# A change to a kernel

A Trainium2 kernel in Tile. Each change is traced through the code before it is run; then its result is given, and at the end why.

## The inputs

The reference program's inputs, by name, type and shape:

~~~text
x: float32 [8, 512, 256]
ctx_1024: float32 [8, 64, 256]
mask_BxSxS2_ik1: int32 [8, 512, 64]
L0_attn_W_q: float32 [256, 256]
L0_attn_W_k: float32 [256, 256]
L0_attn_W_v: float32 [256, 256]
L0_attn_W_o: float32 [256, 256]
L0_attn_W_down_kv: float32 [256, 64]
L0_attn_W_up_k: float32 [64, 256]
L0_attn_W_up_v: float32 [64, 256]
L0_ffn_W_exp: float32 [256, 1024]
L0_ffn_b_exp: float32 [1024]
L0_ffn_up_weights: float32 [10, 512, 2, 2]
L0_ffn_up_bias: float32 [1024]
L0_ffn_down_weights: float32 [10, 512, 2, 2]
L0_ffn_W_con: float32 [1024, 256]
L0_ffn_b_con: float32 [256]
L0_ffn_down_bias: float32 [256]
L1_attn_wq: float32 [1024, 256]
L1_attn_w_kv_down: float32 [128, 256]
L1_attn_w_k_up: float32 [1024, 128]
L1_attn_w_v_up: float32 [1024, 128]
L1_attn_wo: float32 [256, 1024]
L1_xattn_Wq1: float32 [256, 512]
L1_xattn_Wk1: float32 [256, 512]
L1_xattn_Wv1: float32 [256, 512]
L1_xattn_Wk2: float32 [256, 512]
L1_xattn_Wv2: float32 [256, 512]
L1_xattn_Wo: float32 [512, 256]
L1_xattn_bo: float32 [256]
L1_ffn_gamma: float32 [256]
L1_ffn_beta: float32 [256]
L1_ffn_router_w: float32 [8, 256]
L1_ffn_W1: float32 [8, 256, 1024]
L1_ffn_W2: float32 [8, 1024, 256]
~~~

## The kernel

This version passes the check below. Parts that the changes do not touch are left out, as marked.

~~~python
from contextlib import ExitStack, contextmanager
from functools import partial
import numpy as np
import concourse.bass as bass
import concourse.tile as tile
from concourse import mybir
from concourse._compat import with_exitstack
from concourse.masks import make_identity
F32 = mybir.dt.float32
I32 = mybir.dt.int32
AF = mybir.ActivationFunctionType
ALU = mybir.AluOpType
AX = mybir.AxisListType
PSUM = bass.MemoryType.PSUM
P = 128
S = 512
D = 256
S2 = 64
NT = S // P
KC = D // P
NEG = -1.0e30
LN_EPS = 1e-5
SLOT = 2048
BLK = 256
def _pipeline(units, stages, later=None, pieces=1):
    units = list(units)
    for step in range(len(units) + len(stages) - 1):
        for k, stage in enumerate(stages):
            if 0 <= step - k < len(units):
                stage(*units[step - k])
        for _ in range(pieces):
            if later:
                later.pop(0)()
    while later:
        later.pop(0)()
@with_exitstack
def decoder_kernel(ctx: ExitStack, tc: tile.TileContext, a: dict, out: bass.AP):
    nc = tc.nc
    NB = a["x"].shape[0]
    NE = a["mo_w1"].shape[0]
    REGION = NB * S
    NBLK = 2 * REGION // BLK + NE - 1
    ROW = D + NE + 1
    pe, act, dve, pool, sp = nc.tensor, nc.scalar, nc.vector, nc.gpsimd, nc.sync
    const = ctx.enter_context(tc.tile_pool(name="const", bufs=1))
    ring = ctx.enter_context(tc.tile_pool(name="ring", bufs=8))
    work = ctx.enter_context(tc.tile_pool(name="work", bufs=2))
    pp = {}
    @contextmanager
    def psum(name, s, t, o):
        with (
            tc.tile_pool(name=f"ps_s{name}", bufs=s, space=PSUM) as pp["s"],
            tc.tile_pool(name=f"ps_t{name}", bufs=t, space=PSUM) as pp["t"],
            tc.tile_pool(name=f"ps_o{name}", bufs=o, space=PSUM) as pp["o"],
        ):
            yield
    def phase(name):
        return tc.tile_pool(name=name, bufs=2, side="right", reuse_waits="tile")
    def slot(name):
        return ring.tile([P, SLOT], F32, tag="slot", name=name)
    def s_tile(name):
        return pp["s"].tile([P, 2, 512], F32, tag="s", name=name)
    def t_tile(name):
        return pp["t"].tile([P, 4, P], F32, tag="t", name=name)
    def o_tile(name):
        return pp["o"].tile([P, 512], F32, tag="o", name=name)
    n_evac = [0]
    def evac(dst, src):
        n_evac[0] += 1
        if n_evac[0] % 2:
            dve.tensor_copy(dst, src)
        else:
            act.copy(dst, src)
    ident = const.tile([P, P], F32, name="ident")
    make_identity(nc, ident)
    mhalf = const.tile([P, NT], F32, name="mhalf")
    pool.memset(mhalf, -0.5)
    one = const.tile([1, 1], F32, name="one")
    pool.memset(one, 1.0)
    row16 = const.tile([P, 4], F32, name="row16")
# ... lines 81 to 84 left out
    aug = const.tile([P, 1], F32, name="aug")
    dve.tensor_reduce(aug, row16, AX.X, ALU.add)
    noaug = const.tile([P, 1], F32, name="noaug")
    dve.tensor_scalar(noaug, aug, -1.0, 1.0, ALU.mult, ALU.add)
    xs = [const.tile([P, NT, D], F32, name=f"x{b}") for b in range(NB)]
    def load_x(b):
        sp.dma_start(out=xs[b], in_=a["x"][b].rearrange("(i p) d -> p i d", p=P))
    load_x(0)
    def rows(w):
        return w.rearrange("(c p) n -> p c n", p=P)
    w0 = slot("w0")
# ... lines 96 to 104 left out
    wo0 = const.tile([P, KC, D], F32, name="wo0")
    decay = slot("decay").rearrange("p (i n) -> p i n", i=NT)
    sp.dma_start(out=wkT, in_=rows(a["l0_wkT"]))
    sp.dma_start(out=wvT, in_=rows(a["l0_wvT"]))
    sp.dma_start(out=wdown, in_=rows(a["l0_wdown"]))
    sp.dma_start(out=wq0, in_=rows(a["l0_wq"]))
    sp.dma_start(out=wupk, in_=a["l0_wupk"])
    sp.dma_start(out=wupv, in_=a["l0_wupv"])
    sp.dma_start(out=fall, in_=a["decay"][0].partition_broadcast(P))
    sp.dma_start(out=rise, in_=a["decay"][S - 1].partition_broadcast(P))
# ... lines 115 to 117 left out
    sp.dma_start(out=decay, in_=a["decay"].rearrange("(i p) n -> p i n", p=P))
    sp.dma_start(out=wo0, in_=rows(a["l0_wo"]))
    for b in range(1, NB):
        load_x(b)
    wup = slot("wup").rearrange("p (c n) -> p c n", c=KC)
    wdnT = slot("wdnT").rearrange("p (c n) -> p c n", c=KC)
    sp.dma_start(out=wup, in_=rows(a["ff_wexp"]))
    sp.dma_start(out=wdnT, in_=rows(a["ff_wconT"]))
    upb = const.tile([P, 8], F32, name="upb")
    sp.dma_start(out=upb, in_=a["ff_upb"].rearrange("(c p) -> p c", p=P))
    dnb = const.tile([P, D], F32, name="dnb")
    dnb2 = work.tile([P, D], F32, tag="r", name="dnb2", bufs=1)
    sp.dma_start(out=dnb, in_=a["ff_bcon"].partition_broadcast(P))
    sp.dma_start(out=dnb2, in_=a["ff_dbias"].partition_broadcast(P))
    pool.tensor_tensor(dnb, dnb, dnb2, ALU.add)
    bo1 = const.tile([P, D], F32, name="bo1")
    sp.dma_start(out=bo1, in_=a["xa_bo"].partition_broadcast(P))
    ctxT = const.tile([P, KC, NB * S2], F32, name="ctxT")
    sp.dma_start(out=ctxT, in_=rows(a["ctxT"]))
    small = const.tile([P, 16], F32, name="small")
    sp.dma_start(out=small, in_=a["small"])
    hmask, rev = small[:, 0:8], small[:, 8:16]
    def transposed(dst, src, width=D):
        for c in range(width // P):
            t = t_tile("tT")
            for i in range(NT):
                pe.transpose(t[:, i, :], src[:, i, c * P : (c + 1) * P], ident)
            evac(dst[:, c, :], t.rearrange("p i n -> p (i n)"))
    def x_transposed(b):
        xT = work.tile([P, KC, S], F32, tag="xT", name="xT")
        transposed(xT, xs[b])
        return xT
    def normed(dst, r, on_act=False):
        st = work.tile([P, NT, 6], F32, tag="st", name="st")
        mv = work.tile([P, NT, 2], F32, tag="mv", name="mv")
        ve = work.tile([P, NT], F32, tag="ve", name="ve")
        rs = work.tile([P, NT], F32, tag="rs", name="rs")
# ... lines 155 to 168 left out
    def r_tile():
        return work.tile([P, NT, D], F32, tag="r", name="r", bufs=1)
# ... lines 171 to 192 left out
    def p_tile(n=S, bufs=3):
        return ph.tile([P, 2, n], F32, tag="p", name="p", bufs=bufs)
    def pt_tile():
        return ph.tile([P, 2, NT, P], F32, tag="pt", name="pt")
    def col(name, n):
        return work.tile([P, n], F32, tag=name, name=name, bufs=4)
# ... lines 199 to 219 left out
    def probs_transposed(p, pt, n):
        for j in range(2):
            t = t_tile("tP")
            for k in range(n):
                pe.transpose(t[:, k, :], p[:, j, k * P : (k + 1) * P], ident)
            evac(pt[:, j, 0:n, :], t[:, 0:n, :])
    def butterfly_ops(bfly, bias_row, ahead=4):
        def in_turn(*operands):
            tc.keep_in_program_order(pool.tensor_tensor(*operands))
        def coef(name, k, at, rows_):
            w = bfly.tile([P, 512], F32, tag="coef", name="coef", bufs=ahead + 1)
            sp.dma_start(out=w[0:rows_], in_=a[name][k, at].partition_broadcast(rows_))
            return w
        def stage(name, k, ys, cross):
# ... lines 234 to 236 left out
            for y, rows_, n in ys:
                v = y.rearrange("p c (k two s) -> p c k two s", two=2, s=stride)
                va, vb = [[v[:, c, :, j, :] for c in range(n)] for j in range(2)]
                def temp(name):
                    t = bfly.tile([P, KC, 512], F32, tag=name, name=name, bufs=1)
                    return [t[0:rows_, c].rearrange("p (k s) -> p k s", s=stride) for c in range(n)]
                def scaled_by(dst, src, w, rows_=rows_):
                    in_turn(dst, src, w[0:rows_].rearrange("p (k s) -> p k s", s=stride), ALU.mult)
# ... lines 245 to 251 left out
        def stages():
            row = bias_row.unsqueeze(1)
            for k in range(10):
                yield from stage("ff_upw", k, ((wup, P, KC), (row, 1, 1)), (1, 2))
            for k in reversed(range(10)):
                yield from stage("ff_dnw", k, ((wdnT, P, KC),), (2, 1))
# ... lines 258 to 272 left out
    def qk_tiles():
        q = ph.tile([P, S], F32, tag="q", name="q")
        k = ph.tile([P, S], F32, tag="k", name="k")
        return q, k
    def l0_prepare(b):
        def turn(c):
            if c == 0:
                live["xT", b] = work.tile([P, KC, S], F32, tag="xT", name="xT")
            t = t_tile("tT")
            for i in range(NT):
                pe.transpose(t[:, i, :], xs[b][:, i, c * P : (c + 1) * P], ident)
            act.copy(live["xT", b][:, c, :], t.rearrange("p i n -> p (i n)"))
        def latent():
            xT = live["xT", b]
            latT = work.tile([P, S], F32, tag="lat", name="lat")
            o = t_tile("o_lat").rearrange("p i n -> p (i n)")
            for k in range(KC):
                pe.matmul(o[0:64, :], lhsT=wlat[:, k, :], rhs=xT[:, k, :], start=(k == 0), stop=(k == KC - 1))
            act.copy(latT[0:64, :], o[0:64, :])
            live["lat", b] = latT
        def values():
# ... lines 294 to 308 left out
            live["att", b] = work.tile([P, NT, D], F32, tag="att", name="att")
        return [partial(turn, 0), partial(turn, 1), latent, values]
    def l0_project(b, g):
        xT, latT = live["xT", b], live["lat", b]
        q, k = qk_tiles()
        s = s_tile("s_qk")
        for c in range(KC):
            pe.matmul(s[:, 0, :], lhsT=wq0[:, c, g * P : (g + 1) * P], rhs=xT[:, c, :], start=(c == 0), stop=(c == KC - 1))
        pe.matmul(s[:, 1, :], lhsT=wupk[:, g * P : (g + 1) * P], rhs=latT[0:64, :], start=True, stop=True)
        act.copy(q, s[:, 0, :])
        act.activation(k, s[:, 1, :], AF.Identity, bias=aug)
        live["qk", b, g] = q, k
        live["mx", b, g] = col("mx", 16).rearrange("p (i j) -> p i j", i=NT)
        live["diag", b, g] = diags[g % 2]
    def l0_maxima(b, g, i):
        q, k = live["qk", b, g]
        mx = live["mx", b, g]
        for pair in range(2):
            s = s_tile("s_sc")
            for j in range(2):
                h = 32 * (2 * pair + j)
                pe.matmul(
                    s[:, j, :], lhsT=q[h : h + 32, i * P : (i + 1) * P], rhs=k[h : h + 32, :], start=True, stop=True
                )
            for j in range(2):
                h = 2 * pair + j
                dve.tensor_tensor_reduce(
                    out=scored[:, h, :],
                    in0=s[:, j, :],
                    in1=decay[:, i, :],
                    scale=1.0,
                    scalar=-3.0e38,
                    op0=ALU.mult,
                    op1=ALU.max,
                    accum_out=mx[:, i, h : h + 1],
                )
        dve.tensor_tensor(
            live["diag", b, g][:, i],
            scored[:, :, i * P : (i + 1) * P],
            mx[:, i, :].unsqueeze(2).to_broadcast([P, 4, P]),
            ALU.subtract,
        )
    def l0_shift(b, g):
        q, k = live.pop(("qk", b, g))
        mx = live.pop(("mx", b, g))
        dve.tensor_reduce(
            mneg.rearrange("p i (j r) -> p i j r", r=32)[:, :, :, 16], mx.unsqueeze(3), AX.X, ALU.max, negate=True
        )
        t = t_tile("tM")
        for i in range(NT):
            pe.transpose(t[:, i, :], mneg[:, i, :], ident)
        dve.tensor_tensor(q, q, t.rearrange("p i n -> p (i n)"), ALU.add)
        made = []
        for name, x, tab in (("kr", k, rise), ("kf", k, fall), ("qf", q, fall), ("qr", q, rise)):
            t = ph.tile([P, S], F32, tag=name, name=name)
            pool.tensor_tensor(t, x, tab, ALU.mult)
            made.append(t)
        live["st", b, g] = made
    def l0_probs(b, g, kt):
        kr, kf, qf, qr = live["st", b, g]
        diag = live["diag", b, g]
        keys = slice(kt * P, (kt + 1) * P)
        s2 = [s_tile("s_st") for _ in range(2)]
        heads = [(s2[h // 2][:, h % 2, :], h, slice(32 * h, 32 * h + 32)) for h in range(4)]
        if kt > 0:
            for s, h, r in heads:
                pe.matmul(s[:, 0 : kt * P], lhsT=kf[r, keys], rhs=qr[r, 0 : kt * P], start=True, stop=True)
        if kt < NT - 1:
            for s, h, r in heads:
                pe.matmul(s[:, (kt + 1) * P : S], lhsT=kr[r, keys], rhs=qf[r, (kt + 1) * P : S], start=True, stop=True)
        for s, h, r in heads:
            pe.transpose(s[:, keys], diag[:, kt, h, :], ident)
        pts = []
        for s in s2:
            pt = ph.tile([P, 2, S], F32, tag="pt", name="pt", bufs=3)
            act.activation(pt, s, AF.Exp, scale=1.0 / 16.0)
            pts.append(pt)
        live["pt", b, g, kt] = pts
    def l0_values(b, g, kt):
        pts = live.pop(("pt", b, g, kt))
        if kt == 0:
            live["o", b, g] = o_tile("o_pv")
        v, o = vaug[b % 2], live["o", b, g]
        for h in range(4):
            n = (4 * g + h) * 17
            pe.matmul(
                o[32 * h : 32 * h + 32, :],
                lhsT=v[:, kt, n : n + 32],
                rhs=pts[h // 2][:, h % 2, :],
                start=(kt == 0),
                stop=(kt == NT - 1),
            )
        if kt == NT - 1:
            oT = ph.tile([P, S], F32, tag="oT", name="oT", bufs=1)
            act.copy(oT, live.pop(("o", b, g)))
            live["oT", b, g] = oT
            del live["st", b, g], live["diag", b, g]
    def l0_finish(b, g):
        oT, att = live.pop(("oT", b, g)), live["att", b]
        t = t_tile("tO")
        for i in range(NT):
            pe.transpose(t[:, i, :], oT[:, i * P : (i + 1) * P], ident)
        t = t.rearrange("p i (h n) -> p i h n", n=32)
        rsum = col("rsum", 16).rearrange("p (i h) -> p i h", i=NT)
        dve.reciprocal(rsum, t[:, :, :, 16])
        dve.tensor_tensor(
            att[:, :, g * 64 : (g + 1) * 64].rearrange("p i (h n) -> p i h n", h=4),
            t[:, :, :, 0:16],
            rsum.unsqueeze(3).to_broadcast([P, NT, 4, 16]),
            ALU.mult,
        )
    def l0_output(b):
        aT = ph.tile([P, KC, S], F32, tag="aT", name="aT", bufs=1)
        r = r_tile()
        def turn(c):
            t = t_tile("tT")
            for i in range(NT):
                pe.transpose(t[:, i, :], live["att", b][:, i, c * P : (c + 1) * P], ident)
            act.copy(aT[:, c, :], t.rearrange("p i n -> p (i n)"))
        def product(i2):
            o = t_tile("o_out").rearrange("p (j i) n -> p j (i n)", j=2)
            for j in range(2):
                i = 2 * i2 + j
                for c in range(KC):
                    pe.matmul(
                        o[:, j, :], lhsT=aT[:, c, i * P : (i + 1) * P], rhs=wo0[:, c, :], start=(c == 0), stop=(c == KC - 1)
                    )
            dve.tensor_tensor(r[:, 2 * i2 : 2 * i2 + 2, :], o, xs[b][:, 2 * i2 : 2 * i2 + 2, :], ALU.add)
            if i2 == 1:
                normed(xs[b], r, on_act=True)
        return [partial(turn, 0), partial(turn, 1), partial(product, 0), partial(product, 1)]
    with tc.tile_pool(name="bfly", bufs=1, side="right") as bfly, phase("l0_self") as ph, psum("a", 3, 1, 1):
        vaug = [ph.tile([P, NT, 288], F32, name=f"vaug{n}", bufs=1) for n in range(2)]
        mneg = ph.tile([P, NT, P], F32, name="mneg", bufs=1)
        pool.memset(mneg, 0.0)
        for n in range(2):
            pool.memset(vaug[n], 1.0)
        scored = slot("scored").rearrange("p (h n) -> p h n", h=4)
        diags = [slot(f"diag{i}").rearrange("p (i h n) -> p i h n", i=NT, h=4) for i in range(2)]
        dve.tensor_tensor(wkT, wkT, wvT, ALU.add)
        o = o_tile("o_wlat")
        for c in range(KC):
            for k in range(KC):
                pe.matmul(
                    o[:, c * 64 : (c + 1) * 64],
                    lhsT=wkT[:, k, c * P : (c + 1) * P],
                    rhs=wdown[:, k, :],
                    start=(k == 0),
                    stop=(k == KC - 1),
                )
        dve.tensor_copy(wlat.rearrange("p c n -> p (c n)"), o[:, 0 : KC * 64])
        bias_row = bfly.tile([1, 1024], F32, name="bias_row")
        sp.dma_start(out=bias_row, in_=a["ff_bexp"].rearrange("(o n) -> o n", o=1))
        butterfly = butterfly_ops(bfly, bias_row)
        units = [(b, g) for b in range(NB) for g in range(4)]
        later = []
        for piece in l0_prepare(0):
            piece()
        for u in units[:2]:
            l0_project(*u)
        for u in units[:2]:
            for i in range(NT):
                l0_maxima(*u, i)
            if u == units[0]:
                l0_shift(*u)
        for n, (b, g) in enumerate(units):
            ahead2 = units[n + 2] if n + 2 < len(units) else None
            if g == 0 and b + 1 < NB:
                later.extend(l0_prepare(b + 1))
            for kt in range(NT):
                if kt == 0 and ahead2:
                    l0_project(*ahead2)
                l0_probs(b, g, kt)
                if kt:
                    if ahead2:
                        l0_maxima(*ahead2, kt)
                    l0_values(b, g, kt - 1)
                else:
                    if n:
                        l0_values(*units[n - 1], NT - 1)
                    if ahead2:
                        l0_maxima(*ahead2, kt)
                if kt == 1 and n + 1 < len(units):
                    l0_shift(*units[n + 1])
                if kt == 2 and n:
                    l0_finish(*units[n - 1])
                    if g == 0:
                        later.extend(l0_output(b - 1))
                if later:
                    later.pop(0)()
                for _ in range(3 - kt % 2):
                    next(butterfly, None)
        l0_values(*units[-1], NT - 1)
        l0_finish(*units[-1])
        later.extend(l0_output(NB - 1))
        for piece in later:
            piece()
        for _ in butterfly:
            pass
        o = o_tile("o_bias")
        for f in range(8):
            pe.matmul(o[:, f : f + 1], lhsT=bias_row[0:1, f * P : (f + 1) * P], rhs=one, start=True, stop=True)
        dve.tensor_tensor(upb, o[:, 0:8], upb, ALU.add)
    ctx.enter_context(psum("b", 2, 2, 2))
    wqT = slot("wqT").rearrange("p (c n) -> p c n", c=KC)
    wqTp = slot("wqTp").rearrange("p (c n) -> p c n", c=KC)
    kd_ku = slot("kd_ku")
    wkdT = kd_ku[:, 0:256].rearrange("p (c n) -> p c n", c=KC)
    wkuT = kd_ku[:, 256:1280]
    kp_vu = slot("kp_vu")
    wkuTp, wvuT = kp_vu[:, 0:1024], kp_vu[:, 1024:2048]
    woT1 = slot("woT1").rearrange("p (c n) -> p c n", c=8)
    tabs = slot("tabs")
    cs = tabs[:, 0:1024].rearrange("p (t n) -> p t n", t=2)
    causal = tabs[:, 1024:1536]
    sp.dma_start(out=wqT, in_=rows(a["at_wqT"]))
    sp.dma_start(out=wkdT, in_=rows(a["at_wkdT"]))
    sp.dma_start(out=wkuT, in_=a["at_wkuT"])
    sp.dma_start(out=wvuT, in_=a["at_wvuT"])
    sp.dma_start(out=cs, in_=a["rope"].rearrange("t p n -> p t n"))
    sp.dma_start(out=causal, in_=a["causal"])
    sp.dma_start(out=woT1, in_=rows(a["at_woT"]))
    def nothing(*_):
        pass
    def l0x_pre(b, i):
        if i:
            return
        xT = x_transposed(b)
        bd = ph.tile([P, KC, 8, S2], F32, tag="bd", name="bd")
        for c in range(KC):
            pool.tensor_tensor(
                bd[:, c],
                ctxT[:, c, b * S2 : (b + 1) * S2].unsqueeze(1).to_broadcast([P, 8, S2]),
                hmask.unsqueeze(2).to_broadcast([P, 8, S2]),
                ALU.mult,
            )
        mi = ph.tile([P, NT, S2], I32, tag="mi", name="mi")
        sp.dma_start(out=mi, in_=a["mask"][b].rearrange("(i p) k -> p i k", p=P))
        bias = ph.tile([P, NT, S2], F32, tag="bias", name="bias")
        dve.tensor_scalar(bias, mi, 1.0, 1.0e9, ALU.subtract, ALU.mult)
        live["xT", b], live["bd", b], live["bias", b] = xT, bd, bias
    def l0x_scores(b, i):
        xT, bd, bias = live["xT", b], live["bd", b], live["bias", b]
        s = s_tile("s_xs")
        for c in range(KC):
            pe.matmul(
                s[:, c, :],
                lhsT=xT[:, c, i * P : (i + 1) * P],
                rhs=bd[:, c].rearrange("p h k -> p (h k)"),
                start=True,
                stop=True,
            )
        p = p_tile().rearrange("p j n -> p (j n)")[:, 0:1024].rearrange("p (h k) -> p h k", h=16)
        mx, sums = col("mx16", 16), col("sums16", 16)
        dve.scalar_tensor_tensor(
            p,
            s.rearrange("p c (h k) -> p (c h) k", k=S2),
            0.25,
            bias[:, i, :].unsqueeze(1).to_broadcast([P, 16, S2]),
            ALU.mult,
            ALU.add,
        )
        dve.tensor_reduce(mx, p, AX.X, ALU.max)
        dve.tensor_tensor(p, p, mx.unsqueeze(2).to_broadcast([P, 16, S2]), ALU.subtract)
        act.activation(p, p, AF.Exp)
        dve.tensor_reduce(sums, p, AX.X, ALU.add)
        live["p", b, i] = p, sums
    def l0x_transposes(b, i):
        p, sums = live.pop(("p", b, i))
        pf = p.rearrange("p h k -> p (h k)")
        pt = pt_tile().rearrange("p j k n -> p (j k) n")
        for c in range(2):
            t = t_tile("tP")
            for h in range(4):
                pe.transpose(t[:, h, :], pf[:, (4 * c + h) * P : (4 * c + h + 1) * P], ident)
            evac(pt[:, 4 * c : 4 * c + 4, :], t)
        live["pt", b, i] = pt, sums
    def l0x_values(b, i):
        pt, sums = live.pop(("pt", b, i))
        o = o_tile("o_xpv")
        for h in range(8):
            pe.matmul(o[:, h * 32 : (h + 1) * 32], lhsT=pt[:, h, :], rhs=v2[:, b, h, :], start=True, stop=True)
        rsum = col("rsum16", 16)
        dve.reciprocal(rsum, sums)
        if i == 0:
            live["r", b] = ph.tile([P, NT, D], F32, tag="rx", name="rx", bufs=1)
        r = live["r", b]
        dve.tensor_tensor(
            r[:, i, :].rearrange("p (h n) -> p h n", h=16),
            o[:, 0:D].rearrange("p (h n) -> p h n", h=16),
            rsum.unsqueeze(2).to_broadcast([P, 16, 16]),
            ALU.mult,
        )
        pool.tensor_tensor(r[:, i, :], r[:, i, :], xs[b][:, i, :], ALU.add)
        if i == NT - 1:
            normed(xs[b], r)
            behind.extend(([nothing] if b == 0 else []) + [nothing] + ffn(b))
    behind = []
    def half_swapped(dst, src):
        d = dst.rearrange("p (h two n) -> p h two n", two=2, n=32)
        s = src.rearrange("p (h two n) -> p h two n", two=2, n=32)
        for j in range(2):
            pool.tensor_copy(d[:, :, j, :], s[:, :, 1 - j, :])
    for c in range(KC):
        half_swapped(wqTp[:, c, :], wqT[:, c, :])
    half_swapped(wkuTp, wkuT)
    def big_tile(name, bufs=1):
        return ph.tile([P, 8, S], F32, tag="big", name=name, bufs=bufs)
    def ffn(b):
        def start():
            live["xT", b] = x_transposed(b)
        def up(f2):
            xT = live["xT", b]
            s = s_tile("s_h")
            for j in range(2):
                f = 2 * f2 + j
                for c in range(KC):
                    pe.matmul(
                        s[:, j, :],
                        lhsT=wup[:, c, f * P : (f + 1) * P],
                        rhs=xT[:, c, :],
                        start=(c == 0),
                        stop=(c == KC - 1),
                    )
            g = ph.tile([P, 2, S], F32, tag="g", name="g", bufs=6)
            for j in range(2):
                f = 2 * f2 + j
                act.activation(g[:, j, :], s[:, j, :], AF.Gelu, bias=upb[:, f : f + 1])
            live["g", b, f2] = g
        def down(i2):
            if i2 == 0:
                xb = work.tile([P, NT, D], F32, tag="att", name="xb")
                pool.tensor_tensor(xb, xs[b], dnb.unsqueeze(1).to_broadcast([P, NT, D]), ALU.add)
                live["down", b] = xb, r_tile()
            xb, r = live["down", b]
            o = o_tile("o_out").rearrange("p (i n) -> p i n", i=2)
            for j in range(2):
                i = 2 * i2 + j
                for f in range(8):
                    pe.matmul(
                        o[:, j, :],
                        lhsT=live["g", b, f // 2][:, f % 2, i * P : (i + 1) * P],
                        rhs=wdn[:, f, :],
                        start=(f == 0),
                        stop=(f == 7),
                    )
            dve.tensor_tensor(r[:, 2 * i2 : 2 * i2 + 2, :], o, xb[:, 2 * i2 : 2 * i2 + 2, :], ALU.add)
            if i2 == NT // 2 - 1:
                normed(xs[b], r)
        return [start] + [partial(up, f2) for f2 in range(4)] + [partial(down, i2) for i2 in range(2)]
    with phase("l0_context_ffn") as ph:
        v2 = ph.tile([P, NB, 8, 32], F32, tag="v2", name="v2", bufs=1)
        pool.memset(v2, 0.0)
        for b in range(NB):
            for j in range(2):
                sp.dma_start(
                    out=v2[64 * j : 64 * (j + 1), b, :, 16 * j : 16 * (j + 1)],
                    in_=a["ctx"][b * S2 : (b + 1) * S2, :].rearrange("k (h two n) -> k h two n", two=2, n=16)[:, :, j, :],
                )
        wdn = ph.tile([P, 8, D], F32, tag="wdn", name="wdn", bufs=1)
        for f in range(0, 8, 2):
            t = t_tile("tW")
            for j in range(4):
                pe.transpose(t[:, j, :], wdnT[:, j % 2, (f + j // 2) * P : (f + j // 2 + 1) * P], ident)
            evac(wdn[:, f : f + 2, :].rearrange("p f n -> p (f n)"), t.rearrange("p j n -> p (j n)"))
        _pipeline(
            [(b, i) for b in range(NB) for i in range(NT)],
            [l0x_pre, l0x_scores, l0x_transposes, l0x_values],
            behind,
            pieces=2,
        )
    def big_tile(name, bufs=1):
        return ph.tile([P, 8, S], F32, tag="big", name=name, bufs=bufs)
    dram = ctx.enter_context(tc.tile_pool(name="dram", bufs=1, space=bass.MemoryType.DRAM))
    rows_in = dram.tile([NE * REGION, ROW], F32, name="rows_in")
    total = dram.tile([NB * S + P, D], F32, name="total")
    keep = ctx.enter_context(tc.tile_pool(name="routing", bufs=1))
    inumbers = keep.tile([P, NB * NT + NE], I32, name="inumbers")
    numbers = keep.tile([P, NB * NT + NE], F32, name="numbers")
    tokens_at = keep.tile([P, NB * NT + 1], F32, name="tokens_at")
    pool.iota(inumbers[:, 0 : NB * NT + 1], pattern=[[P, NB * NT + 1]], base=0, channel_multiplier=1)
    dve.tensor_copy(tokens_at, inumbers[:, 0 : NB * NT + 1])
    zero = keep.tile([P, ROW], F32, name="zero")
    pool.memset(zero, 0.0)
    dve.tensor_copy(zero[:, D + NE : D + NE + 1], tokens_at[:, NB * NT : NB * NT + 1])
    fills = rows_in.rearrange("(n r p) d -> n p r d", p=P, r=NT)
    for n in range(NE * REGION // (NT * P)):
        sp.dma_start(out=fills[n], in_=zero.unsqueeze(1).to_broadcast([P, NT, ROW]))
    def roped(dst, s):
        ab = ph.tile([P, 2, S], F32, tag="rope", name="rope")
        dve.tensor_tensor(ab, s, cs, ALU.mult)
        pool.tensor_tensor(dst, ab[:, 0, :], ab[:, 1, :], ALU.add)
    def l1_pre(b, c, i):
        if i:
            return
        if c == 0:
            xT = x_transposed(b)
            latT = work.tile([P, S], F32, tag="lat", name="lat")
            o = o_tile("o_lat")
            for k in range(KC):
                pe.matmul(o, lhsT=wkdT[:, k, :], rhs=xT[:, k, :], start=(k == 0), stop=(k == KC - 1))
            evac(latT, o)
            live["xT", b], live["lat", b] = xT, latT
        xT, latT = live["xT", b], live["lat", b]
        cols = slice(c * P, (c + 1) * P)
        q, k = qk_tiles()
        s = s_tile("s_q")
        for j, w in enumerate((wqT, wqTp)):
            for kc in range(KC):
                pe.matmul(s[:, j, :], lhsT=w[:, kc, cols], rhs=xT[:, kc, :], start=(kc == 0), stop=(kc == KC - 1))
        roped(q, s)
        s = s_tile("s_k")
        for j, w in enumerate((wkuT, wkuTp)):
            pe.matmul(s[:, j, :], lhsT=w[:, cols], rhs=latT, start=True, stop=True)
        roped(k, s)
        t = t_tile("t_v")
        for j in range(NT):
            pe.matmul(t[:, j, :], lhsT=latT[:, j * P : (j + 1) * P], rhs=wvuT[:, cols], start=True, stop=True)
        v = ph.tile([P, NT, P], F32, tag="vc", name="vc")
        act.copy(v, t)
        live["qkv", b, c] = q, k, v
    def scaled(p, sums, n):
        rsum = col("rsum", 4)
        dve.reciprocal(rsum[:, 0:2], sums[:, 0:2])
        for j in range(2):
            dve.tensor_scalar(p[:, j, 0:n], p[:, j, 0:n], rsum[:, j : j + 1], None, ALU.mult)
    put_off = []
    def l1_scores(b, c, i):
        q, k, _ = live["qkv", b, c]
        n = (i + 1) * P
        s = s_tile("s_sc")
        for j in range(2):
            h = 64 * j
            pe.matmul(
                s[:, j, 0:n], lhsT=q[h : h + 64, i * P : (i + 1) * P], rhs=k[h : h + 64, 0:n], start=True, stop=True
            )
        p = p_tile(bufs=4)
        sums = col("sums", 4)
        masked_softmax(s, p, causal[:, S - n : S], n, 1.0 / 8.0, (ALU.add, ALU.max), sums, 0)
        scaled(p, sums, n)
        live["p", b, c, i] = p
    def l1_transposes(b, c, i):
        pt = pt_tile()
        probs_transposed(live.pop(("p", b, c, i)), pt, i + 1)
        live["pt", b, c, i] = pt
    def out_tile(b, c, i):
        if i == 0:
            live["o", b, c] = o_tile("o_pv")
        return live["o", b, c][:, i * P : (i + 1) * P]
    def out_done(b, c, w, n, plus, then=None):
        if c == 0:
            live["aT", b] = big_tile("aT")
        aT = live["aT", b]
        evac(aT[:, c, :], live.pop(("o", b, c)))
        if c == n - 1:
            project_and_norm(b, aT, w, n, plus(), put_off)
            if then:
                then(b)
    def l1_values(b, c, i):
        pt = live.pop(("pt", b, c, i))
        _, _, v = live["qkv", b, c]
        o = out_tile(b, c, i)
        for k in range(i + 1):
            for j in range(2):
                pe.matmul(
                    o[64 * j : 64 * (j + 1)],
                    lhsT=v[:, k, 64 * j : 64 * (j + 1)],
                    rhs=pt[:, j, k, :],
                    start=(k == 0),
                    stop=(k == i),
                )
        if i == NT - 1:
            out_done(b, c, woT1, 8, lambda: xs[b])
    with phase("l1_self") as ph:
        _pipeline(
            [(b, c, i) for b in range(NB) for c in range(8) for i in range(NT)],
            [l1_pre, l1_scores, nothing, l1_transposes, l1_values],
            put_off,
        )
    q1_k1 = slot("q1_k1")
    v1_k2 = slot("v1_k2")
    v2_o = slot("v2_o")
    wq1 = q1_k1[:, 0:1024].rearrange("p (c n) -> p c n", c=KC)
    wk1 = q1_k1[:, 1024:2048].rearrange("p (c n) -> p c n", c=KC)
    wv1 = v1_k2[:, 0:1024].rearrange("p (c n) -> p c n", c=KC)
    wk2 = v1_k2[:, 1024:2048].rearrange("p (c n) -> p c n", c=KC)
    wv2 = v2_o[:, 0:1024].rearrange("p (c n) -> p c n", c=KC)
    wo1 = v2_o[:, 1024:2048].rearrange("p (c n) -> p c n", c=4)
    for dst, name in ((wk2, "xa_wk2"), (wv2, "xa_wv2"), (wq1, "xa_wq1"), (wk1, "xa_wk1"), (wv1, "xa_wv1"), (wo1, "xa_wo")):
        sp.dma_start(out=dst, in_=rows(a[name]))
    NC2 = NB * S2
    k2 = slot("k2").rearrange("p (c n) -> p c n", c=4)
    for c in range(4):
        o = o_tile("o_k2")
        for kc in range(KC):
            pe.matmul(
                o[:, 0:NC2],
                lhsT=wk2[:, kc, c * P : (c + 1) * P],
                rhs=ctxT[:, kc, :],
                start=(kc == 0),
                stop=(kc == KC - 1),
            )
        evac(k2[:, c, 0:NC2], o[:, 0:NC2])
    def l1x_pre(b, c, i):
        if i:
            return
        if c == 0:
            xT = x_transposed(b)
            o = o_tile("o_v2")
            for kc in range(KC):
                pe.matmul(
                    o[0:S2, :], lhsT=ctxT[:, kc, b * S2 : (b + 1) * S2], rhs=wv2[:, kc, :], start=(kc == 0), stop=(kc == KC - 1)
                )
            vx = work.tile([P, S], F32, tag="lat", name="vx")
            evac(vx[0:S2, :], o[0:S2, :])
            live["xT", b], live["vx", b] = xT, vx
        xT = live["xT", b]
        cols = slice(c * P, (c + 1) * P)
        q, k = qk_tiles()
        s = s_tile("s_qk")
        for j, w in enumerate((wq1, wk1)):
            for kc in range(KC):
                pe.matmul(s[:, j, :], lhsT=w[:, kc, cols], rhs=xT[:, kc, :], start=(kc == 0), stop=(kc == KC - 1))
        act.mul(q, s[:, 0, :], 0.125)
        dve.tensor_copy(k, s[:, 1, :])
        t = t_tile("t_v")
        for j in range(NT):
            for kc in range(KC):
                pe.matmul(
                    t[:, j, :],
                    lhsT=xT[:, kc, j * P : (j + 1) * P],
                    rhs=wv1[:, kc, cols],
                    start=(kc == 0),
                    stop=(kc == KC - 1),
                )
        v = ph.tile([P, NT, P], F32, tag="vc", name="vc")
        act.copy(v, t)
        live["qkv", b, c] = q, k, v
    def l1x_scores(b, c, i):
        q, k, _ = live["qkv", b, c]
        p = p_tile(S + S2, bufs=4)
        sums = col("sums", 4)
        nm = col("nm", 2)
        for j in range(2):
            h = 64 * j
            lhsT = q[h : h + 64, i * P : (i + 1) * P]
            s = s_tile("s_sc").rearrange("p t n -> p (t n)")
            pe.matmul(s[:, 0:S], lhsT=lhsT, rhs=k[h : h + 64, :], start=True, stop=True)
            pe.matmul(s[:, S : S + S2], lhsT=lhsT, rhs=k2[h : h + 64, c, b * S2 : (b + 1) * S2], start=True, stop=True)
            dve.tensor_reduce(nm[:, j : j + 1], s[:, 0 : S + S2], AX.X, ALU.max, negate=True)
            act.activation(
                p[:, j, :], s[:, 0 : S + S2], AF.Exp, bias=nm[:, j : j + 1], accum_out=sums[:, j : j + 1]
            )
        scaled(p, sums, S + S2)
        live["p", b, c, i] = p
    def l1x_transposes(b, c, i):
        p = live.pop(("p", b, c, i))
        pt = pt_tile()
        probs_transposed(p, pt, NT)
        t = t_tile("tP2")
        for j in range(2):
            pe.transpose(t[0:S2, j, :], p[:, j, S : S + S2], ident)
        pt2 = ph.tile([P, 2, P], F32, tag="pt2", name="pt2")
        evac(pt2[0:S2], t[0:S2, 0:2, :])
        live["pt", b, c, i] = pt, pt2
    def l1x_values(b, c, i):
# ... lines 875 to 890 left out
        def plus():
            xb = work.tile([P, NT, D], F32, tag="att", name="xb")
            pool.tensor_tensor(xb, xs[b], bo1.unsqueeze(1).to_broadcast([P, NT, D]), ALU.add)
            return xb
        if i == NT - 1:
            out_done(b, c, wo1, 4, plus, routed)
    gb = keep.tile([P, 2, KC], F32, name="gb")
    sp.dma_start(out=gb[:, 0, :], in_=a["mo_gamma"].rearrange("(c p) -> p c", p=P))
    sp.dma_start(out=gb[:, 1, :], in_=a["mo_beta"].rearrange("(c p) -> p c", p=P))
    rw = keep.tile([P, KC, NE], F32, name="rw")
    sp.dma_start(out=rw, in_=rows(a["mo_rwT"]))
    ones = keep.tile([P, P], F32, name="ones")
    under = keep.tile([P, P], F32, name="under")
# ... lines 904 to 907 left out
    steps = keep.tile([P, REGION // BLK], F32, name="steps")
    region = keep.tile([P, NE], F32, name="region")
    count = keep.tile([P, NE], F32, name="count")
# ... lines 911 to 916 left out
    def e_tile(name):
        return work.tile([P, NT, NE], F32, tag=name, name=name, bufs=1)
    def e_col(name):
        return work.tile([P, NT], F32, tag=name, name=name, bufs=1)
    def over_e(c):
        return c.unsqueeze(2).to_broadcast([P, NT, NE])
    def over_i(c):
        return c.unsqueeze(1).to_broadcast([P, NT, NE])
    def route_norm(b):
        z = keep.tile([P, NT, ROW], F32, tag="zr", name="z")
        normed(z[:, :, 0:D], xs[b])
        dve.tensor_scalar(xs[b], xs[b], 2.0, None, ALU.mult)
        sp.dma_start(out=total[b * S : (b + 1) * S, :].rearrange("(i p) d -> p i d", p=P), in_=xs[b])
        live["z", b] = z
    def route_transposes(b):
        z = live["z", b]
        xnT = work.tile([P, KC, S], F32, tag="xT", name="xnT")
# ... lines 934 to 982 left out
    def route_places(b):
# ... lines 984 to 996 left out
        for k in range(2):
            dve.tensor_tensor(hit, picks[k], rank, ALU.mult)
            dve.tensor_reduce(place, hit, AX.X, ALU.add)
            row = work.tile([P, NT], I32, tag=f"irow{k}", name="irow", bufs=2)
# ... lines 1001 to 1008 left out
    def routed(b):
        put_off.extend(partial(f, b) for f in (route_norm, route_transposes, route_picks, route_places))
# ... lines 1011 to 1017 left out
    def f_tile(name, shape):
        return ph.tile(shape, F32, name=name, bufs=1)
# ... lines 1020 to 1047 left out
    itab = ph.tile([1, 2, NBLK], I32, name="itab", bufs=1)
# ... lines 1049 to 1057 left out
    def moe_load(n):
        cells = ph.tile([1, 2], I32, tag="cells", name="cells", bufs=8)
        dve.tensor_copy(cells, itab[:, :, n])
        e = sp.value_load(cells[0:1, 0:1], min_val=0, max_val=NE - 1)
        m = sp.value_load(cells[0:1, 1:2], min_val=0, max_val=NE * REGION // BLK - 1)
        w1 = slot("we1").rearrange("p (c n) -> p c n", c=KC)
        w2 = slot("we2").rearrange("p (f n) -> p f n", f=8)
        xr = ph.tile([P, BLK // P, ROW], F32, tag="xr", name="xr", bufs=5)
        sp.dma_start(out=xr, in_=by_block[bass.ds(m, 1)].rearrange("o p i d -> p (o i) d"))
        sp.dma_start(out=w1, in_=a["mo_w1"][bass.ds(e, 1)].rearrange("o (c p) n -> p (o c) n", p=P))
        sp.dma_start(out=w2, in_=a["mo_w2"][bass.ds(e, 1)].rearrange("o (f p) n -> p (o f) n", p=P))
        live["load", n] = xr, w1, w2, cells
    def moe_pre(n):
        xr = live["load", n][0]
        xnT = ph.tile([P, KC, BLK], F32, tag="xnT", name="xnT")
# ... lines 1073 to 1084 left out
    def moe_up(n):
        _, w1, _, _ = live["load", n]
        xnT = live.pop(("xnT", n))
        h = ph.tile([P, 8, BLK], F32, tag="h", name="h")
# ... lines 1089 to 1102 left out
    def moe_down(n):
# ... lines 1104 to 1115 left out
        wt = ph.tile([P, BLK // P, NE], F32, tag="wt", name="wt", bufs=2)
        share = ph.tile([P, BLK // P], F32, tag="share", name="share", bufs=2)
        to = ph.tile([P, BLK // P], I32, tag="to", name="to", bufs=4)
# ... lines 1119 to 1125 left out
        y = ph.tile([P, BLK // P, D], F32, tag="y", name="y", bufs=3)
# ... lines 1127 to 1137 left out
    for b in range(NB):
        t = ph.tile([P, NT, D], F32, tag="last", name="last", bufs=4)
        sp.dma_start(out=t, in_=total[b * S : (b + 1) * S, :].rearrange("(i p) d -> p i d", p=P))
        y = ph.tile([P, NT, D], F32, tag="y_out", name="y_out", bufs=2)
        normed(y, t, on_act=True)
        sp.dma_start(out=out[b].rearrange("(i p) d -> p i d", p=P), in_=y)
def _shape_constants():
# ... lines 1145 to 1152 left out
    rope = np.stack([np.tile(cos.T, (2, 1)), np.tile(sin.T, (2, 1))])
    p = np.arange(P)
    causal = np.zeros((P, S), f)
    causal[:, S - P :] = np.where(p[None, :] > p[:, None], f(NEG), f(0.0))
    small = np.zeros((P, 16), f)
    small[:, 0:8] = p[:, None] // 16 == np.arange(8)[None, :]
    small[:, 8:16] = 8 - np.arange(8)
    return {"decay": decay, "rope": rope, "causal": causal, "small": small}
def _padded_heads(w):
    w = w.reshape(w.shape[0], -1, 16)
    return np.pad(w, ((0, 0), (0, 0), (0, 16))).reshape(w.shape[0], -1)
def _arrays(i):
    i = {k: np.asarray(v) for k, v in i.items()}
    ctx = i["ctx_1024"].reshape(-1, D)
    def maps(w):
        return w.transpose(0, 2, 3, 1).reshape(10, 4, 512)
    laid = {
# ... lines 1170 to 1187 left out
        "ff_dbias": i["L0_ffn_down_bias"],
        "at_wqT": i["L1_attn_wq"].T,
        "at_wkdT": i["L1_attn_w_kv_down"].T,
        "at_wkuT": i["L1_attn_w_k_up"].T,
        "at_wvuT": i["L1_attn_w_v_up"].T,
        "at_woT": i["L1_attn_wo"].T,
        "xa_wq1": i["L1_xattn_Wq1"],
        "xa_wk1": i["L1_xattn_Wk1"],
# ... lines 1196 to 1208 left out
def kernel(**inputs):
# ... lines 1210 to 1213 left out
    for name, v in _arrays(inputs).items():
        arrays[f"in_{name}"] = v
        args[name] = nc.dram_tensor(f"in_{name}", v.shape, mybir.dt.from_np(v.dtype), kind="ExternalInput").ap()
    out = nc.dram_tensor("out_0", arrays["in_x"].shape, F32, kind="ExternalOutput").ap()
# ... lines 1218 to 1222 left out
~~~

## The check

Each version is built for the chip and then run in the instruction-level simulator with its race detector on. The run must end, and the outputs must be finite and agree with the reference within bounds. A version can fail by a data race, a semaphore race, a deadlock, NaN or inf, wrong values, a read of memory that it has not written, or a refusal by the build. The simulator fills memory that was never written with NaN and refuses most reads of bytes that still belong to an earlier tile. Tile gives a tile its slot at its first write; tiles of one tag take their slots in the order in which the code first writes them, while other ready work may be reordered; a deadlock over slots is found when the kernel is built.

## Change 1, to the kernel above

~~~diff
--- before.py
+++ after.py
@@ -521,13 +521,14 @@
     tabs = slot("tabs")
     cs = tabs[:, 0:1024].rearrange("p (t n) -> p t n", t=2)
     causal = tabs[:, 1024:1536]
-    sp.dma_start(out=wqT, in_=rows(a["at_wqT"]))
-    sp.dma_start(out=wkdT, in_=rows(a["at_wkdT"]))
-    sp.dma_start(out=wkuT, in_=a["at_wkuT"])
-    sp.dma_start(out=wvuT, in_=a["at_wvuT"])
-    sp.dma_start(out=cs, in_=a["rope"].rearrange("t p n -> p t n"))
-    sp.dma_start(out=causal, in_=a["causal"])
-    sp.dma_start(out=woT1, in_=rows(a["at_woT"]))
+    def weights_of_layer_1():
+        sp.dma_start(out=wqT, in_=rows(a["at_wqT"]))
+        sp.dma_start(out=wkdT, in_=rows(a["at_wkdT"]))
+        sp.dma_start(out=wkuT, in_=a["at_wkuT"])
+        sp.dma_start(out=wvuT, in_=a["at_wvuT"])
+        sp.dma_start(out=cs, in_=a["rope"].rearrange("t p n -> p t n"))
+        sp.dma_start(out=causal, in_=a["causal"])
+        sp.dma_start(out=woT1, in_=rows(a["at_woT"]))
     def nothing(*_):
         pass
     def l0x_pre(b, i):
@@ -609,9 +610,6 @@
         s = src.rearrange("p (h two n) -> p h two n", two=2, n=32)
         for j in range(2):
             pool.tensor_copy(d[:, :, j, :], s[:, :, 1 - j, :])
-    for c in range(KC):
-        half_swapped(wqTp[:, c, :], wqT[:, c, :])
-    half_swapped(wkuTp, wkuT)
     def big_tile(name, bufs=1):
         return ph.tile([P, 8, S], F32, tag="big", name=name, bufs=bufs)
     def ffn(b):
@@ -665,6 +663,10 @@
                     out=v2[64 * j : 64 * (j + 1), b, :, 16 * j : 16 * (j + 1)],
                     in_=a["ctx"][b * S2 : (b + 1) * S2, :].rearrange("k (h two n) -> k h two n", two=2, n=16)[:, :, j, :],
                 )
+        weights_of_layer_1()
+        for c in range(KC):
+            half_swapped(wqTp[:, c, :], wqT[:, c, :])
+        half_swapped(wkuTp, wkuT)
         wdn = ph.tile([P, 8, D], F32, tag="wdn", name="wdn", bufs=1)
         for f in range(0, 8, 2):
             t = t_tile("tW")
~~~

### Trace

Step 1. The hunks, in order.
- Hunk 1 (after `tabs = slot("tabs")`): seven `sp.dma_start` lines move into the body of `weights_of_layer_1()`. They touch ring tiles `wqT`, `kd_ku`, `kp_vu`, `tabs` and `woT1`, all of tag "slot". Operands and order among the seven are the same.
- Hunk 2 (after `half_swapped`): the loop filling `wqTp` and the call filling `wkuTp` are removed. They are GpSimd copies.
- Hunk 3 (inside `with phase("l0_context_ffn") as ph:`, after the `v2` DMAs and before `wdn`): `weights_of_layer_1()` is called, then the three half-swap lines run. No shape, pool, PSUM bank or index changes.

Step 2. Are the names bound at the call? `wqT`, `wkdT`, `wkuT`, `wvuT`, `cs`, `causal` and `woT1` are assigned in the kernel body just above the `def`, and the call runs later. No printed line rebinds any of them, nor `rows`, between the two. `half_swapped` is defined before the `with`, and its body uses only its arguments and `pool`. The loop variable `c` leaks into the kernel scope, but `l0x_pre`, `l0x_scores` and `ffn` each bind their own `c`. Names close.

Step 3. Does anything read the weights between the old and the new place? The code between consists of definitions (`nothing`, `l0x_pre` through `l0x_values`, `half_swapped`, `big_tile`, `ffn`), `behind = []`, the `v2` allocation, `pool.memset(v2, 0.0)` and the `v2` DMAs. The definitions execute nothing. The memset writes `v2`, and the DMAs read `a["ctx"]`. None names a layer 1 weight. The first readers other than `half_swapped` are `l1_pre` (`wkdT`, `wqT`, `wqTp`, `wkuT`, `wkuTp`, `wvuT`), `roped` (`cs`), `l1_scores` (`causal`) and `l1_values` through `woT1`. All are traced in `with phase("l1_self")`, after hunk 3.

Step 4. Who writes each byte before it is read? `wqT`: 2 x 1024 columns, whole slot, by its DMA. `kd_ku`: columns 0:256 by the `wkdT` DMA and 256:1280 by the `wkuT` DMA; the rest is unread. `kp_vu`: 1024:2048 by the `wvuT` DMA and 0:1024 by the second half-swap. `tabs`: 0:1024 by `cs` and 1024:1536 by `causal`.
For `wqTp`, take c = 0: `d` is [P, 16, 2, 32]. With j = 0, `d[:, :, 0, :]` takes `s[:, :, 1, :]`; with j = 1, the other half. c = 1 does the same for the last 1024 columns. Every byte of `wqTp` is written, and the source DMA is traced before the copies. Tile records that as a read after write and emits the wait.

Step 5. Does the first-write order of tag "slot" change, and can eight slots hold the tiles? The order before: `wqT`, `kd_ku` (by `wkdT`), `kp_vu` (by `wvuT`), `tabs`, `woT1`, then `wqTp` by GpSimd. After: the same six in the same order, since the function body keeps the sequence and the half-swap follows it. No other ring tile is first written between the two places: `v2` comes from `ph`.
The ring tiles alive then are `wup` (read in `up`) and `wdnT` (read by the `wdn` transposes). Two plus six is eight, which equals `bufs=8`.
Of the other old tiles, `decay`, `scored`, both `diags` and the one behind `wq0`, `fall` and `rise` have their last reads in the first phase. `w0` and its views are in partly left-out lines, but a reader of them would be in `l0_prepare`, `l0_project` or the `wlat` product, again in that phase. The moved writes need no release of `wdnT` or `wup`, so the fact that the `wdn` transposes still lie ahead in the code does not hold a slot they need.

Step 6. Is there a wait cycle through the queues? On SP the order is now: `v2` DMAs (eight if NB is 4, two per batch in general), then the seven weight DMAs, then `mi` in `l0x_pre`. The first `v2` DMA waits for `pool.memset(v2, 0.0)`. That memset waits for the right-side tiles of the first phase whose bytes `v2` takes. Those releases depend on attention and butterfly work. The butterfly's own SP loads (`coef`) are traced earlier, before the `with` of the first phase closes, so in code order they do not stand behind the weights.
On GpSimd the order is now: memset of `v2`, four copies for `wqTp`, two for `wkuTp`, then the `bd` products. The first copy waits for the `wqT` DMA, which waits for a ring slot of the first phase and, by queue, for the `v2` DMAs, which need only the memset ahead of that copy. SP needs GpSimd's memset, GpSimd then needs SP's weight DMA: a chain that runs forward in code order, with no edge back.
If the scheduler moves ready work, the memset still has no dependence on the weights. No cycle.

Step 7. Can a moved write race with an old reader of its slot? For example, the `wqT` DMA may fall onto the bytes of an old slot that the tensor engine or VectorE read in the first phase. The ring pool stays open from the start to the end of the kernel, and a slot passes on only through the release that depends on all accessors of the old tile. The move puts the writes later in the trace, so each such reader is still traced before its overwriter. The DMA waits for completion semaphores rather than for queue position, as the Trainium skill's "DMA: Bandwidth & Descriptors" asks of dependent transfers. This closes on the release edge.

Step 8. Does entering `ph` before the weight writes change placement? The phase pool is on `side="right"` and holds its own tiles; ring tiles use the ring's reserved slots. No tile is added and no `bufs` changes, so there is no space to sum.

Step 9. Operand legality and Pool neighbours. The half-swap copies are SBUF to SBUF in fp32 and stay on the same partitions. The Trainium skill's "GPSIMD Engine Reference" warns that a Pool instruction reading partitions another core wrote just before may read stale bytes. Here each core reads only its own 16 partitions, and the source was written by a DMA. The preceding neighbour, `memset(v2)`, shares no bytes with them. The following `bd` products read `ctxT` and `hmask`, not `wqTp`.

Step 10. Are `v2` values disturbed? The order memset, then DMAs into disjoint column halves at partitions 0-63 and 64-127, is unchanged. `wdn` is still transposed from `wdnT` with `ident`, and no moved line writes either.

Step 11. Weighing. No step leads to a failure. The riskiest new access is the GpSimd read of `wqT` now placed behind the `v2` work that itself ties SP to GpSimd. It closes on `pool.memset(v2, 0.0)` standing ahead of both and needing no weight. The second risk, slots, closes on the unchanged first-write order and the count of eight. The forecast is that the version passes, with the weights merely loaded a little later.

Verdict before the run: it passes the check (chance of passing: 95 in 100).

### Result

The version passed the check.

## Why change 1 passed

A near version failed with a data race:

~~~text
RaceCondition: Single-core race (core 0)
WRITE(scored_153) without proper synchronization with prior op READ(wqT_6437) which is Pool instruction #437, but this WRITE is only synchronized with Pool instructions through #424.
Prior Instruction I-6443 :  PL TensorCopy wait:S[PE_49]>=2664 out=[dt.float32@wqTp_6438_set:[[2048, 128], [64, 16], [1, 32]]] in=[dt.float32@wqT_6437_set+32:[[2048, 128], [64, 16], [1, 32]]] 
[cut]
~~~

From that version to this one:

~~~diff
--- before.py
+++ after.py
@@ -611,7 +611,4 @@
         for j in range(2):
             pool.tensor_copy(d[:, :, j, :], s[:, :, 1 - j, :])
-    for c in range(KC):
-        half_swapped(wqTp[:, c, :], wqT[:, c, :])
-    half_swapped(wkuTp, wkuT)
     def big_tile(name, bufs=1):
         return ph.tile([P, 8, S], F32, tag="big", name=name, bufs=bufs)
@@ -668,4 +665,7 @@
                 )
         weights_of_layer_1()
+        for c in range(KC):
+            half_swapped(wqTp[:, c, :], wqT[:, c, :])
+        half_swapped(wkuTp, wkuT)
         wdn = ph.tile([P, 8, D], F32, tag="wdn", name="wdn", bufs=1)
         for f in range(0, 8, 2):
~~~

The easiest place to break was the order of the half-swap against the loads. With the `sp.dma_start` lines wrapped in `weights_of_layer_1()`, nothing writes `wqT` until that function is called. In this version the call stands directly before `half_swapped(wqTp[:, c, :], wqT[:, c, :])`, so the DMA is `wqT`'s first write, gives it a ring slot behind the old tile's release, and each Pool copy out of `wqT` depends on it; the copies out of `wkuT` depend on the `wkuT` DMA in the same way.

The near version left the `half_swapped` lines at their old place, above the `with` that calls `weights_of_layer_1()`. The Pool `TensorCopy` I-6443 then read `wqT_6437` with no write traced before it. The message shows the effect: `WRITE(scored_153)` against that READ, Pool instruction #437, while the write is synchronised with Pool only through #424. So the copy read bytes on which `scored` was also written, with no edge between them. The copy's one printed wait, `S[PE_49]>=2664`, did not order it against that write. Likely the read of `wqT` added no wait of its own because only a first write assigns a slot; the builder's handling of an unwritten tile is not printed.

That a tile gets its slot at its first write comes from the stated check; that its readers must be traced after that write is inferred from it, and the message confirms the missing order.

On a chip. No chip run of this version is shown, and a pass in the simulator leaves that open.

The trace in hindsight. The forecast was right. Step 4 decided it: the `wqT` and `wkuT` DMAs are traced before the copies that read them, and step 7 adds the release edge toward old readers of the slot. Recounted: six new ring tiles plus `wup` and `wdnT` make eight against `bufs=8`; two `v2` DMAs per batch; four copies for `wqTp`, two for `wkuTp`. Step 5 rested partly on left-out lines for the readers of `w0`; the pass settles that doubt, together with the slot and queue cycle doubts of steps 5 and 6. Step 11 ranked the Pool read of `wqT` as riskiest but closed it on the `v2` memset, which answers a deadlock; the near version's race is answered by step 4.

To carry over. When loads are wrapped in a function and called later, check that every reader of the loaded tiles, including copies that build a second table, is traced after the call and not left at the loads' old place.
